# Second attention stage: per-image means moved to a different PSUM tensor and slot, normalisation reordered on the vector engine, loop peeling adjusted

A Trainium2 kernel in raw Bass, reviewed for correctness before it was run.

## The reference

~~~python
import numpy as np
import jax
import jax.numpy as jnp
def _softmax(x, axis=-1):
    return jax.nn.softmax(x, axis=axis)
def _gelu(x):
    return jax.nn.gelu(x, approximate=True)
def _silu(x):
    return jax.nn.silu(x)
def _sigmoid(x):
    return jax.nn.sigmoid(x)
def _layernorm(x, axis=-1, eps=1e-05):
    m = jnp.mean(x, axis=axis, keepdims=True)
    v = jnp.var(x, axis=axis, keepdims=True)
    return (x - m) / jnp.sqrt(v + eps)
def _scatter_add(tgt, idx, src, axis=0):
    return tgt.at[idx].add(src)
def _segment_sum(src, seg, n):
    return jax.ops.segment_sum(src, seg, n)
kernel_name = 'mk_vit_tower_postln_d1_tok_img768_r4_3446f7'
def setup_inputs(seed: int=0):
    np.random.seed(seed)
    _w = jnp.asarray
    def _rec_inputs():
        import jax
        import jax.numpy as jnp
        _rk = jax.random.key(seed)
        x = -0.00040386 + 0.999972 * jax.random.normal(jax.random.fold_in(_rk, 1), (64, 3, 128, 128), jnp.float32)
        return x
    x = _rec_inputs()
    def _L0_tok_setup():
        import jax, jax.numpy as jnp
        import numpy as np
        P = 16
        WIN = 64
        NH = 12
        def _layernorm(x, g, b, eps=1e-05):
            m = x.mean(-1, keepdims=True)
            v = ((x - m) ** 2).mean(-1, keepdims=True)
            return (x - m) * jax.lax.rsqrt(v + eps) * g + b
        def _sinusoidal_pe(n, d):
            pos = jnp.arange(n, dtype=jnp.float32)[:, None]
            i = jnp.arange(d // 2, dtype=jnp.float32)[None, :]
            ang = pos / jnp.power(10000.0, 2.0 * i / d)
            pe = jnp.zeros((n, d), jnp.float32)
            pe = pe.at[:, 0::2].set(jnp.sin(ang)).at[:, 1::2].set(jnp.cos(ang))
            return pe
        key = jax.random.key(seed)
        ks = jax.random.split(key, 8)
        B, C, H, W, D, F = (16, 3, 128, 128, 192, 768)
        s = lambda k, shape: jax.random.normal(k, shape, jnp.float32) * 0.02
        return {'input': jax.random.normal(ks[0], (B, C, H, W), jnp.float32), 'patch_w': s(ks[1], (D, C, P, P)), 'patch_b': jnp.zeros((D,), jnp.float32), 'ln_g': jnp.ones((D,), jnp.float32), 'ln_b': jnp.zeros((D,), jnp.float32), 'qkv_w': s(ks[2], (D, 3 * D)), 'qkv_b': jnp.zeros((3 * D,), jnp.float32), 'proj_w': s(ks[3], (D, D)), 'proj_b': jnp.zeros((D,), jnp.float32), 'ff1_w': s(ks[4], (D, F)), 'ff1_b': jnp.zeros((F,), jnp.float32), 'ff2_w': s(ks[5], (F, D)), 'ff2_b': jnp.zeros((D,), jnp.float32)}
    _L0_tok_all = _L0_tok_setup()
    _L0_tok_in = {k: v for k, v in _L0_tok_all.items() if k in ('patch_w', 'patch_b', 'ln_g', 'ln_b', 'qkv_w', 'qkv_b', 'proj_w', 'proj_b', 'ff1_w', 'ff1_b', 'ff2_w', 'ff2_b')}
    del _L0_tok_all
    def _L0_attn_setup():
        import jax, jax.numpy as jnp
        import numpy as np
        N_HEADS = 12
        key = jax.random.key(seed)
        ks = jax.random.split(key, 5)
        B, N, D = (16, 256, 192)
        x = jax.random.normal(ks[0], (B, N, D), dtype=jnp.float32)
        w_qkv = jax.random.normal(ks[1], (D, 3 * D), dtype=jnp.float32) * D ** (-0.5)
        b_qkv = jax.random.normal(ks[2], (3 * D,), dtype=jnp.float32) * 0.02
        w_proj = jax.random.normal(ks[3], (D, D), dtype=jnp.float32) * D ** (-0.5)
        b_proj = jax.random.normal(ks[4], (D,), dtype=jnp.float32) * 0.02
        return {'x': x, 'w_qkv': w_qkv, 'b_qkv': b_qkv, 'w_proj': w_proj, 'b_proj': b_proj}
    _L0_attn_all = _L0_attn_setup()
    _L0_attn_in = {k: v for k, v in _L0_attn_all.items() if k in ('w_qkv', 'b_qkv', 'w_proj', 'b_proj')}
    del _L0_attn_all
    def _L0_ffn_setup():
        import jax, jax.numpy as jnp
        import numpy as np
        B, T, H, F, E = (128, 32, 192, 768, 3)
        key = jax.random.key(seed)
        ks = jax.random.split(key, 4)
        s = 0.02
        return {'x': jax.random.normal(ks[0], (B, T, H), jnp.float32), 'Wg': jax.random.normal(ks[1], (E, H), jnp.float32) * s, 'W1': jax.random.normal(ks[2], (E, H, F), jnp.float32) * s, 'b1': jnp.zeros((E, F), jnp.float32), 'W2': jax.random.normal(ks[3], (E, F, H), jnp.float32) * s, 'b2': jnp.zeros((E, H), jnp.float32)}
    _L0_ffn_all = _L0_ffn_setup()
    _L0_ffn_in = {k: v for k, v in _L0_ffn_all.items() if k in ('Wg', 'W1', 'b1', 'W2', 'b2')}
    del _L0_ffn_all
    return {'x': x, 'L0_tok_patch_w': _L0_tok_in['patch_w'], 'L0_tok_patch_b': _L0_tok_in['patch_b'], 'L0_tok_ln_g': _L0_tok_in['ln_g'], 'L0_tok_ln_b': _L0_tok_in['ln_b'], 'L0_tok_qkv_w': _L0_tok_in['qkv_w'], 'L0_tok_qkv_b': _L0_tok_in['qkv_b'], 'L0_tok_proj_w': _L0_tok_in['proj_w'], 'L0_tok_proj_b': _L0_tok_in['proj_b'], 'L0_tok_ff1_w': _L0_tok_in['ff1_w'], 'L0_tok_ff1_b': _L0_tok_in['ff1_b'], 'L0_tok_ff2_w': _L0_tok_in['ff2_w'], 'L0_tok_ff2_b': _L0_tok_in['ff2_b'], 'L0_attn_w_qkv': _L0_attn_in['w_qkv'], 'L0_attn_b_qkv': _L0_attn_in['b_qkv'], 'L0_attn_w_proj': _L0_attn_in['w_proj'], 'L0_attn_b_proj': _L0_attn_in['b_proj'], 'L0_ffn_Wg': _L0_ffn_in['Wg'], 'L0_ffn_W1': _L0_ffn_in['W1'], 'L0_ffn_b1': _L0_ffn_in['b1'], 'L0_ffn_W2': _L0_ffn_in['W2'], 'L0_ffn_b2': _L0_ffn_in['b2']}
def reference(x, L0_tok_patch_w, L0_tok_patch_b, L0_tok_ln_g, L0_tok_ln_b, L0_tok_qkv_w, L0_tok_qkv_b, L0_tok_proj_w, L0_tok_proj_b, L0_tok_ff1_w, L0_tok_ff1_b, L0_tok_ff2_w, L0_tok_ff2_b, L0_attn_w_qkv, L0_attn_b_qkv, L0_attn_w_proj, L0_attn_b_proj, L0_ffn_Wg, L0_ffn_W1, L0_ffn_b1, L0_ffn_W2, L0_ffn_b2):
    import jax
    import jax.numpy as jnp
    def _L0_tok_ref(input, patch_w, patch_b, ln_g, ln_b, qkv_w, qkv_b, proj_w, proj_b, ff1_w, ff1_b, ff2_w, ff2_b):
        import jax, jax.numpy as jnp
        import numpy as np
        P = 16
        WIN = 64
        NH = 12
        def _layernorm(x, g, b, eps=1e-05):
            m = x.mean(-1, keepdims=True)
            v = ((x - m) ** 2).mean(-1, keepdims=True)
            return (x - m) * jax.lax.rsqrt(v + eps) * g + b
        def _sinusoidal_pe(n, d):
            pos = jnp.arange(n, dtype=jnp.float32)[:, None]
            i = jnp.arange(d // 2, dtype=jnp.float32)[None, :]
            ang = pos / jnp.power(10000.0, 2.0 * i / d)
            pe = jnp.zeros((n, d), jnp.float32)
            pe = pe.at[:, 0::2].set(jnp.sin(ang)).at[:, 1::2].set(jnp.cos(ang))
            return pe
        B, C, H, W = input.shape
        D = patch_w.shape[0]
        dh = D // NH
        xp = input.reshape(B, C, H // P, P, W // P, P)
        x = jnp.einsum('bchpwq,dcpq->bhwd', xp, patch_w) + patch_b
        x = x.reshape(B, -1, D)
        x = _layernorm(x, ln_g, ln_b)
        N = x.shape[1]
        x = x + _sinusoidal_pe(N, D)
        def ff(y):
            return jax.nn.gelu(y @ ff1_w + ff1_b) @ ff2_w + ff2_b
        def sparse_attn(y):
            nW = N // WIN
            qkv = (y @ qkv_w + qkv_b).reshape(B, nW, WIN, 3, NH, dh)
            q, k, v = (qkv[:, :, :, 0], qkv[:, :, :, 1], qkv[:, :, :, 2])
            scores = jnp.einsum('bwqhd,bwkhd->bwhqk', q, k) * dh ** (-0.5)
            a = jax.nn.softmax(scores, axis=-1)
            o = jnp.einsum('bwhqk,bwkhd->bwqhd', a, v).reshape(B, N, D)
            return o @ proj_w + proj_b
        identity = x
        x = ff(x)
        x = sparse_attn(x)
        x = x + identity
        identity = x
        x = ff(x)
        x = x + identity
        return x
    def _L0_attn_ref(x, w_qkv, b_qkv, w_proj, b_proj):
        import jax, jax.numpy as jnp
        import numpy as np
        N_HEADS = 12
        B, N, D = x.shape
        H = N_HEADS
        hd = D // H
        scale = hd ** (-0.5)
        qkv = x @ w_qkv + b_qkv
        qkv = qkv.reshape(B, N, 3, H, hd)
        qkv = jnp.transpose(qkv, (2, 0, 3, 1, 4))
        q, k, v = (qkv[0], qkv[1], qkv[2])
        scores = jnp.einsum('bhqd,bhkd->bhqk', q, k) * scale
        attn = jax.nn.softmax(scores, axis=-1)
        out = jnp.einsum('bhqk,bhkd->bhqd', attn, v)
        out = jnp.transpose(out, (0, 2, 1, 3)).reshape(B, N, D)
        return out @ w_proj + b_proj
    def _L0_ffn_ref(x, Wg, W1, b1, W2, b2):
        import jax, jax.numpy as jnp
        import numpy as np
        B, T, H, F, E = (128, 32, 192, 768, 3)
        scores = jax.nn.softmax(jnp.mean(x, axis=1) @ Wg.T, axis=-1)
        _, idx = jax.lax.top_k(scores, 1)
        sel = idx[:, 0]
        h = jax.nn.gelu(jnp.einsum('bth,ehf->betf', x, W1) + b1[None, :, None, :], approximate=False)
        y = jnp.einsum('betf,efh->beth', h, W2) + b2[None, :, None, :]
        w = scores * jax.nn.one_hot(sel, E, dtype=scores.dtype)
        out = jnp.einsum('beth,be->bth', y, w)
        return out
    h = _L0_tok_ref(x, L0_tok_patch_w, L0_tok_patch_b, L0_tok_ln_g, L0_tok_ln_b, L0_tok_qkv_w, L0_tok_qkv_b, L0_tok_proj_w, L0_tok_proj_b, L0_tok_ff1_w, L0_tok_ff1_b, L0_tok_ff2_w, L0_tok_ff2_b)
    h = _layernorm(h + _L0_attn_ref(h, L0_attn_w_qkv, L0_attn_b_qkv, L0_attn_w_proj, L0_attn_b_proj), axis=-1)
    h = _layernorm(h + _L0_ffn_ref(h, L0_ffn_Wg, L0_ffn_W1, L0_ffn_b1, L0_ffn_W2, L0_ffn_b2), axis=-1)
    return h
_drawn_inputs = setup_inputs
def setup_inputs(seed=0):
    import zlib
    import numpy as np
    out = dict(_drawn_inputs(seed))
    spreads = {'L0_tok_patch_b': (0.0, 0.1),
     'L0_tok_ln_g': (1.0, 0.2),
     'L0_tok_ln_b': (0.0, 0.1),
     'L0_tok_qkv_b': (0.0, 0.3),
     'L0_tok_proj_b': (0.0, 0.1),
     'L0_tok_ff1_b': (0.0, 0.1),
     'L0_tok_ff2_b': (0.0, 0.1),
     'L0_ffn_b1': (0.0, 0.66),
     'L0_ffn_b2': (0.0, 0.1)}
    factors = {'L0_tok_qkv_w': 5.885, 'L0_attn_b_qkv': 3.542, 'L0_attn_b_proj': 4.035}
    for name, (base, spread) in spreads.items():
        noise = np.random.default_rng([zlib.crc32(name.encode()), seed]).standard_normal(out[name].shape)
        drawn = base * np.exp(spread * noise) if base else spread * noise
        out[name] = jnp.asarray(drawn.astype(out[name].dtype))
    for name, factor in factors.items():
        out[name] = (out[name] * factor).astype(out[name].dtype)
    return out
~~~

## The kernel before

This version passed the check below.

Parts that the change does not touch are left out, as marked.

~~~python
from contextlib import ExitStack
import numpy as np
import concourse.bass as bass
from concourse import mybir
F32 = mybir.dt.float32
F32R = mybir.dt.float32r
BF16 = mybir.dt.bfloat16
F16 = mybir.dt.float16
I32 = mybir.dt.int32
ACT = mybir.ActivationFunctionType
ALU = mybir.AluOpType
AX = mybir.AxisListType
P = 128
IMGS, TOK = 64, 64
D, FF, NH, DH = 192, 768, 12, 16
FA, FB = 128, 64
TILE = 512
NT = IMGS * TOK // TILE
BLK = TILE // P
NC = FF // P
PC = 3 * 16 * 16 // P
EPS = 1e-5
NE = 3
GRP = TILE // TOK
NB = IMGS // GRP + NE - 1
SLOTS = NB * GRP
W_FF = NC * 4 * P
W_MOE = 2 * FF + NC * D
W1C = 2 * (2 * FF) + NC
W2C = 2 * NC * D + D
SC = NH * TOK
HP = NH // 2
HA = FA // DH
HBN = NH - HA
VW = 2 * DH + 2
# ... lines 36 to 64 left out
class Memory:
# ... lines 66 to 73 left out
    def sb(self, name, shape, dt):
        return self.ctx.enter_context(self.nc.sbuf_tensor(f"{self.stage}_{name}", shape, dt))
    def ps(self, name, shape, dt=F32):
        return self.ctx.enter_context(self.nc.psum_tensor(f"{self.stage}_{name}", shape, dt))
    def sem(self, name):
        self.semaphores.append(self.nc.alloc_semaphore(f"{self.stage}_{name}"))
# ... lines 80 to 247 left out
def ff_stage(nc, stored, name, state_in, state_out, w_ff, b_ff, ident_d, residual, operands=None, experts=None):
    LAG, HB = 3, 4
    RING = 6
    with ExitStack() as ctx:
# ... lines 252 to 281 left out
        CH = W_FF // NC
# ... lines 283 to 295 left out
        with nc.Block() as block:
# ... lines 297 to 337 left out
            def _(pool):
# ... lines 339 to 350 left out
                def store(t, u):
# ... lines 352 to 357 left out
                    pool.wait_ge(s_ol, 2 * t + 2)
                    pool.dma_start(state_out[:, :, bass.ds(t * TILE, TILE)], out[:, u].bitcast(F32)).then_inc(s_st[u], 16)
                tiles(pool, store, NT - 1)
                for s in s_st:
                    pool.wait_ge(s, 16 * NT // 2)
            @block.scalar
            def _(act):
# ... lines 365 to 368 left out
                def finish(t, u):
                    act.wait_ge(s_ff2, NC * t + NC)
                    need(act, s_st[u], 8 * (t - u))
                    nc.scalar.activation(out[:, u, 0], acc[u][0][:], ACT.Identity, bias=bias[:, NC:NC + 1]).then_inc(s_oh, 1)
                    nc.scalar.activation(out[:, u, 2], acc[u][1][:], ACT.Identity, bias=bias[:, NC + 1:]).then_inc(s_oh, 1)
                def body(t, u):
                    if isinstance(t, int) and t == NT:
# ... lines 376 to 391 left out
            def _(dve):
                for f in range(NC):
                    dve.wait_ge(s_wh, f + 1)
                    nc.vector.tensor_tensor(chunk(wl, f), chunk(wraw, f), chunk(wh, f).bitcast(F32), ALU.subtract).then_inc(s_wl, 1)
                dve.wait_ge(s_idl, 16)
                dve.wait_ge(s_bias, 16)
                nc.vector.tensor_copy(ident[:].rearrange("p k c -> p (k c)"), idraw[:]).then_inc(s_id, 1)
                def finish(t, u):
                    dve.wait_ge(s_oh, 2 * t + 1)
                    nc.vector.scalar_tensor_tensor(out=out[:, u, 1], in0=acc[u][0][:], scalar=bias[:, NC:NC + 1],
                                                   in1=out[:, u, 0].bitcast(F32), op0=ALU.add,
                                                   op1=ALU.subtract).then_inc(s_ol, 1)
                    dve.wait_ge(s_oh, 2 * t + 2)
                    low = out[FB:P, u, 2]
                    nc.vector.scalar_tensor_tensor(out=low, in0=acc[u][1][FB:P], scalar=bias[FB:P, NC + 1:],
                                                   in1=low.bitcast(F32), op0=ALU.add, op1=ALU.subtract).then_inc(s_ol, 1)
                def body(t, u):
                    if isinstance(t, int) and t == NT:
                        return finish(t - 1, 1 - u)
                    for f in range(NC):
# ... lines 412 to 416 left out
                        nc.vector.tensor_tensor(gl[:, n % RING], g[:, n % HB], gh[:, n % RING].bitcast(F32),
                                                ALU.subtract).then_inc(s_gl, 1)
                        if f == LAG + 1 and not (isinstance(t, int) and t == 0):
                            finish(t - 1, 1 - u)
# ... lines 421 to 461 left out
def att_stage(nc, stored, name, state_in, state_res, w_att, cols_d, ident_d, state_out=None, rows_d=None, sel_d=None,
              hidden=None, means=None, operands=None):
    normed = state_out is None
    WP = D if normed else 2 * P
    WQ = 4 * P + D
    LASTS = NT * BLK
    with ExitStack() as ctx:
# ... lines 469 to 526 left out
        WK, WV, WO = weights(0), weights(4 * P), weights(WQ)
        cuts = (0, 2 * P, 4 * P, WQ, WQ + WP)
        WCH = len(cuts) - 1
# ... lines 530 to 547 left out
        with nc.Block() as block:
            @block.sync
            def _(sp):
# ... lines 551 to 555 left out
                if normed:
                    sp.dma_start(rows[:], rows_d).then_inc(s_c, 16)
                    sp.dma_start(sel[:], sel_d).then_inc(s_c, 16)
                sp.dma_start(x[:, 1].bitcast(F32), state_in[:, :, TILE:2 * TILE]).then_inc(s_x[1], 16)
                sp.dma_start(res[:, 0].bitcast(F32), state_res[:, :, 0:TILE]).then_inc(s_res[0], 16)
# ... lines 561 to 575 left out
                def body(t, u):
                    last = isinstance(t, int) and t >= NT - 1
                    if not last:
# ... lines 579 to 581 left out
                        sp.dma_start(res[:, 1 - u].bitcast(F32),
                                     state_res[:, :, bass.ds((t + 1) * TILE, TILE)]).then_inc(s_res[1 - u], 16)
                def load_x(t, u):
                    sp.wait_ge(s_v, 2 * (t - 1))
                    sp.dma_start(x[:, u].bitcast(F32), state_in[:, :, bass.ds(t * TILE, TILE)]).then_inc(s_x[u], 16)
                place(0, 0, 0)
                place(0, 0, 1)
# ... lines 589 to 598 left out
            def _(pool):
                if normed:
                    nc.gpsimd.memset(half[:], -0.5).then_inc(s_half, 1)
                    pool.wait_ge(s_half, 1)
                def slot(t, u, j):
                    n = BLK * t + j
                    with_norm = normed and not (isinstance(n, int) and not 4 <= n < LASTS + 4)
                    if with_norm:
                        pool.wait_ge(s_ve, n - 3)
                        nc.gpsimd.tensor_tensor(rstd[:], ve[:], half[:], ALU.pow).then_inc(s_rt, 1)
                    if not (isinstance(t, int) and t >= NT):
                        pool.wait_ge(s_eh, n + 1)
                        need(pool, s_t, n - 1)
                        nc.gpsimd.tensor_tensor(el[:, j % 2], ee[:, j % 2], eh[:, j % 2], ALU.subtract).then_inc(s_el, 1)
                    if with_norm:
                        pool.wait_ge(s_oh, n - 3)
                        pool.dma_start(hidden[bass.ds((n - 4) * P, P), :], out[:, j % 2]).then_inc(s_st[j % 2], 16)
                    if j == 0 and out_of(t, j) is not None:
                        pool.wait_ge(s_oh, 2 * (t - 1))
                        pool.wait_ge(s_ol, 2 * (t - 1))
                        pool.dma_start(state_out[:, :, bass.ds((t - 2) * TILE, TILE)], out[:, 0].bitcast(F32)).then_inc(s_st[0], 16)
                tiles(pool, lambda t, u: [slot(t, u, j) for j in range(BLK)], NT, 1 if normed else 2)
                if not normed:
                    slot(NT + 1, (NT + 1) % 2, 0)
                if normed:
                    pool.wait_ge(s_st[0], 16 * LASTS // 2)
                    pool.wait_ge(s_st[1], 16 * LASTS // 2)
                else:
                    pool.wait_ge(s_st[0], 16 * NT)
            @block.scalar
            def _(act):
                act.wait_ge(s_w, 16)
                for k in range(WCH):
                    nc.scalar.copy(part(wh, k), part(wraw, k)).then_inc(s_wh, 1)
                act.wait_ge(s_c, 80 if normed else 48)
                nc.scalar.copy(idr[:].rearrange("p a b -> p (a b)"), idraw).then_inc(s_id, 1)
                nc.scalar.copy(idh[:], idf[:]).then_inc(s_id, 1)
                def project(t, u, j):
                    act.wait_ge(s_qk, 4 * t + j + 1)
                    b = cols[:, j:j + 1]
# ... lines 639 to 642 left out
                    else:
                        need(act, s_sc, BLK * (t - 1))
                        dst = q[:, u, 2 * (j - 2)].rearrange("p (s n) -> p s n", n=P)[:, :, 0:TOK]
                        src = pq[:].rearrange("p (s n) -> p s n", n=TOK)
                        nc.scalar.activation(dst, src, ACT.Identity, bias=b).then_inc(s_qkh, 1)
                def value_first(t, u, v):
                    k = 2 * t + v
# ... lines 650 to 652 left out
                    need(act, s_vpa, 2 * k)
                    nc.scalar.copy(vt[:, :, 0], src).then_inc(s_va, 1)
                def value_second(t, u, v):
                    act.wait_ge(s_vr, 2 * t + v + 1)
# ... lines 657 to 665 left out
                def place_v(copy, u, v, par, i):
                    src = vt[TOK * i:TOK * i + TOK].rearrange("p b t (h c d) -> p (b t) h c d", c=2, d=DH)[:, :, :, par]
                    dst = vb[TOK * par:TOK * par + TOK, u, i, 6 * v:6 * v + 6, :, DH * par:DH * par + DH]
                    return copy(dst, src)
                def slot(t, u, j):
                    n = BLK * t + j
                    if not (isinstance(n, int) and not 3 <= n < LASTS + 3):
# ... lines 673 to 683 left out
                    if not (isinstance(t, int) and t >= NT):
                        act.wait_ge(s_sub, n + 1)
                        need(act, s_el, n - 1)
                        nc.scalar.activation(ee[:, j % 2], es[:], ACT.Exp, scale=DH ** -0.5).then_inc(s_ex, 1)
# ... lines 688 to 691 left out
                    if made is not None:
# ... lines 693 to 695 left out
                        a = 0 if j == 3 else 1
                        nc.scalar.activation(out[:, 0, 2 * a], pp[:], ACT.Identity, bias=cols[:, 6 + a:7 + a]).then_inc(s_oh, 1)
                    if not (isinstance(n, int) and not 2 <= n < LASTS + 2):
                        act.wait_ge(s_nm, 2 * (n - 1))
                        nc.scalar.copy(o[:, D:], o[:, FA:D]).then_inc(s_dup, 1)
                    if not (isinstance(n, int) and not 1 <= n < LASTS + 1):
                        act.wait_ge(s_t, n)
                        need(act, s_pv, n - 2)
                        nc.scalar.copy(et[:, (j + 1) % 2, 1], pt[:, 1, 0:SC]).then_inc(s_tl, 1)
                    if of:
                        value_third(*of)
                    if not (isinstance(t, int) and t >= NT - 1) and j % 2:
                        value_first(t + 1, 1 - u, j // 2)
                for j in range(BLK):
                    project(0, 0, j)
                    if j % 2:
                        value_first(0, 0, j // 2)
                        value_second(0, 0, j // 2)
                        value_third(0, 0, j // 2)
                tiles(act, lambda t, u: [slot(t, u, j) for j in range(BLK)], NT, 1 if normed else 2)
                if not normed:
                    slot(NT + 1, (NT + 1) % 2, 0)
            @block.vector
            def _(dve):
                for k in range(WCH):
                    dve.wait_ge(s_wh, k + 1)
                    nc.vector.tensor_tensor(part(wl, k), part(wraw, k), part(wh, k).bitcast(F32), ALU.subtract).then_inc(s_wl, 1)
                def project(t, u, j):
                    dve.wait_ge(s_qkh, 4 * t + j + 1)
                    b = cols[:, j:j + 1]
                    if j < 2:
                        if j == 0:
                            for unit in range(2):
                                need(dve, s_kb[unit], 16 * 16 * (t - 1))
                        nc.vector.scalar_tensor_tensor(out=ks[:, u, j, 1], in0=pq[:], scalar=b,
                                                       in1=ks[:, u, j, 0].bitcast(F32), op0=ALU.add,
                                                       op1=ALU.subtract).then_inc(s_qkl, 1)
                        return
                    r = slice(0, P) if j == 2 else slice(FB, P)
# ... lines 735 to 738 left out
                    nc.vector.scalar_tensor_tensor(out=lo, in0=src, scalar=cols[r, j:j + 1], in1=hi.bitcast(F32),
                                                   op0=ALU.add, op1=ALU.subtract).then_inc(s_qkl, 1)
                def rest(t, u, v):
                    k = 2 * t + v
                    src = pv[:, 0:2 * D].rearrange("p (b d) -> p b d", b=2)
                    dve.wait_ge(s_va, k + 1)
                    nc.vector.tensor_tensor(vr[:, 0], src, vt[:, :, 0], ALU.subtract).then_inc(s_vr, 1)
                def second_rest(t, u, v):
                    dve.wait_ge(s_vb2, 2 * t + v + 1)
                    nc.vector.tensor_tensor(vr[:, 1], vr[:, 0], vt[:, :, 1], ALU.subtract).then_inc(s_vr2, 1)
                def place_values(t, u, v):
                    k = 2 * t + v
                    dve.wait_ge(s_vc, k + 1)
                    need(dve, s_pv, BLK * (t - 1))
                    for i in range(2):
                        src = vt[TOK * i:TOK * i + TOK].rearrange("p b t (h c d) -> p (b t) h c d", c=2, d=DH)[:, :, :, 0]
                        dst = vb[0:TOK, u, i, 6 * v:6 * v + 6, :, 0:DH]
                        nc.vector.tensor_copy(dst, src).then_inc(s_vpd, 1)
                def slot(t, u, j):
                    n = BLK * t + j
# ... lines 759 to 763 left out
                    if not (isinstance(n, int) and not 3 <= n < LASTS + 3):
# ... lines 765 to 767 left out
                        nc.vector.scalar_tensor_tensor(out=ot[:, ou, 1, at], in0=po[:, 0:P], scalar=cols[:, 4:5],
                                                       in1=ot[:, ou, 0, at].bitcast(F32), op0=ALU.add,
                                                       op1=ALU.subtract).then_inc(s_otl, 1)
                        low = ot[FB:P, ou, 2, at]
                        nc.vector.scalar_tensor_tensor(out=low, in0=po[FB:P, P:2 * P], scalar=cols[FB:P, 5:6],
                                                       in1=low.bitcast(F32), op0=ALU.add,
                                                       op1=ALU.subtract).then_inc(s_otl, 1)
                    if not (isinstance(t, int) and t >= NT):
                        dve.wait_ge(s_mx, n + 1)
                        need(dve, s_ex, n)
                        nc.vector.tensor_tensor(es[:].rearrange("p (h k) -> p h k", h=NH), s3,
                                                mx[:].unsqueeze(2).broadcast_to([P, NH, TOK]), ALU.subtract).then_inc(s_sub, 1)
                    of = value_of(t, u, j)
                    if of:
# ... lines 782 to 785 left out
                    if made is not None:
                        a = 0 if j == 3 else 1
                        dve.wait_ge(s_oh, made + 1)
                        r, c = (slice(FB, P), 2) if a else (slice(0, P), 1)
                        nc.vector.scalar_tensor_tensor(out=out[r, 0, c], in0=pp[r], scalar=cols[r, 6 + a:7 + a],
                                                       in1=out[r, 0, 2 * a].bitcast(F32), op0=ALU.add,
                                                       op1=ALU.subtract).then_inc(s_ol, 1)
                    with_norm = normed and not (isinstance(n, int) and not 4 <= n < LASTS + 4)
                    c = n - 3
                    if with_norm:
                        dve.wait_ge(s_pj, c)
                        nc.vector.tensor_tensor(y[:], pp[:, 0:D], rows[:], ALU.add).then_inc(s_y, 1)
                        dve.wait_ge(s_y, c)
                        nc.vector.bn_stats(st[:], y[:]).then_inc(s_bs, 1)
                        dve.wait_ge(s_bs, c)
                        nc.vector.memset(mark[:], 0.0)
                        nc.vector.bn_aggr(mv[:], st[:]).then_inc(s_ag, 1)
                        dve.wait_ge(s_ag, c)
                        nc.vector.tensor_scalar(ve[:], mv[:, 1:2], EPS, None, ALU.add).then_inc(s_ve, 1)
                    if not (isinstance(n, int) and not 2 <= n < LASTS + 2):
                        dve.wait_ge(s_pv, n - 1)
                        need(dve, s_ot, n - 2)
                        for i in range(2):
                            r = slice(TOK * i, TOK * i + TOK)
                            pr = po[r, 0:HP * 2 * VW].rearrange("p (h i w) -> p h i w", h=HP, i=2)[:, :, i]
                            nc.vector.reciprocal(rs[r].rearrange("p (h c) -> p h c", c=2), pr[:, :, 2 * DH:]).then_inc(s_rc, 1)
                        for i in range(2):
                            r = slice(TOK * i, TOK * i + TOK)
                            pr = po[r, 0:HP * 2 * VW].rearrange("p (h i w) -> p h i w", h=HP, i=2)[:, :, i]
                            dve.wait_ge(s_rc, 2 * (n - 2) + i + 1)
                            nc.vector.tensor_tensor(o[r, 0:D].rearrange("p (h c d) -> p h c d", h=HP, c=2),
                                                    pr[:, :, 0:2 * DH].rearrange("p h (c d) -> p h c d", c=2),
                                                    rs[r].rearrange("p (h c) -> p h c", c=2).unsqueeze(3).broadcast_to([TOK, HP, 2, DH]),
                                                    ALU.mult).then_inc(s_nm, 1)
                    if not (isinstance(n, int) and not 1 <= n < LASTS + 1):
                        dve.wait_ge(s_t, n)
                        need(dve, s_pv, n - 2)
                        nc.vector.tensor_copy(et[:, (j + 1) % 2, 0], pt[:, 0, 0:SC]).then_inc(s_th, 1)
                    if of:
                        place_values(*of)
                    if not (isinstance(t, int) and t >= NT - 1) and j % 2:
                        rest(t + 1, 1 - u, j // 2)
                    if with_norm:
                        dve.wait_ge(s_rt, c)
                        need(dve, s_mm, c - 1)
                        need(dve, s_st[j % 2], 8 * (n - 4 - j % 2))
                        nc.vector.tensor_scalar(out[:, j % 2], y[:], mv[:, 0:1], rstd[:], ALU.subtract,
                                                ALU.mult).then_inc(s_oh, 1)
                for j in range(BLK):
                    project(0, 0, j)
                    if j % 2:
                        rest(0, 0, j // 2)
                        second_rest(0, 0, j // 2)
                        place_values(0, 0, j // 2)
                dve.wait_ge(s_c, 80 if normed else 48)
                tiles(dve, lambda t, u: [slot(t, u, j) for j in range(BLK)], NT, 1 if normed else 2)
                if not normed:
                    slot(NT + 1, (NT + 1) % 2, 0)
                if normed:
                    dve.wait_ge(s_mm, LASTS)
                    nc.vector.tensor_copy(means[:, 0:IMGS], pp[:, 2 * P:2 * P + IMGS]).then_inc(s_me, 1)
                    nc.vector.tensor_copy(means[0:FB, IMGS:2 * IMGS], pp[0:FB, 3 * P:3 * P + IMGS]).then_inc(s_me, 1)
            @block.tensor
            def _(pe):
                def project(t, u, j):
                    xs = (x[:, u, 0], x[:, u, 1], x[:, u, 2])
                    if j == 0:
                        need(pe, s_x[u], 8 * (t - u) + 16)
                    need(pe, s_qkl, 4 * t + j)
                    product_fm(nc, pq[:], WK, slice(P * j, P * j + P), xs).then_inc(s_qk, 1)
                    if j % 2:
                        v = j // 2
                        need(pe, s_vr, 2 * t + v)
                        for b in range(2):
                            at = slice(P * (2 * v + b), P * (2 * v + b) + P)
                            last = product_tm(nc, pv[:, D * b:D * b + D], tuple(k[:, at] for k in xs), WV, slice(0, D))
                        last.then_inc(s_v, 1)
                def scores(t, u, j):
                    n = BLK * t + j
                    unit, g = j // 2, j % 2
                    pe.wait_ge(s_kb[unit], 16 * 16 * (t + 1))
                    pe.wait_ge(s_qkl, 4 * t + 4)
                    need(pe, s_sub, n)
                    for a in range(2):
                        kb = (kbA, kbB)[a]
                        o_ = sc[:, 0:HA * TOK] if a == 0 else sc[:, HA * TOK:SC]
                        for i in range(2):
                            at = slice(P * g + TOK * i, P * g + TOK * i + TOK)
                            kh, kl = kb[:, unit, 0, :, at], kb[:, unit, 1, :, at]
                            own = slice(P * (2 * j + i) - TOK * i, P * (2 * j + i) - TOK * i + P)
                            if a == 0:
                                qh, ql = q[:, u, 0, own], q[:, u, 1, own]
                                nc.tensor.matmul(o_, qh, kh, start=i == 0, stop=False)
                                nc.tensor.matmul(o_, qh, kl, start=False, stop=False)
                                last = nc.tensor.matmul(o_, ql, kh, start=False, stop=i == 1)
                            else:
                                qb = q[:, u, 2, own]
                                nc.tensor.matmul(o_, qb, kh, start=i == 0, stop=False)
                                last = nc.tensor.matmul(o_, qb, kl, start=False, stop=i == 1)
                    last.then_inc(s_sc, 1)
                def slot(t, u, j):
                    n = BLK * t + j
                    if not (isinstance(t, int) and t >= NT):
                        scores(t, u, j)
                    if not (isinstance(n, int) and not 3 <= n < LASTS + 3):
                        pe.wait_ge(s_nm, 2 * (n - 2))
                        pe.wait_ge(s_dup, n - 2)
                        for k in range(2):
                            last = nc.tensor.transpose(po[:, P * k:P * k + P], o[:, P * k:P * k + P], idf[:])
                        last.then_inc(s_ot, 1)
                    if not (isinstance(t, int) and t >= NT - 1):
                        project(t + 1, 1 - u, j)
                    if not (isinstance(n, int) and not 2 <= n < LASTS + 2):
                        jj, uu = (j - 2) % 4, u if j >= 2 else 1 - u
                        pe.wait_ge(s_th, n - 1)
                        pe.wait_ge(s_tl, n - 1)
                        need(pe, s_otl, 2 * (n - 2))
                        if jj == 0 or jj == 2:
                            tt = (t if j >= 2 else t - 1)
                            pe.wait_ge(s_vpa, 4 * tt + 2 * (jj // 2) + 2)
                            pe.wait_ge(s_vpd, 4 * tt + 2 * (jj // 2) + 2)
# ... lines 907 to 916 left out
                        need(pe, s_tl, n - 1)
                        for e, src in ((0, eh), (1, el)):
                            for hp in range(HP):
                                last = nc.tensor.transpose(pt[:, e, P * hp:P * hp + P], src[:, (j + 1) % 2, P * hp:P * hp + P], idh[:])
                        last.then_inc(s_t, 1)
                    if not normed and j >= 2 and not at_start(t):
                        a, uu = j - 2, 1 - u
                        pe.wait_ge(s_otl, 2 * BLK * t)
                        need(pe, s_ol, 2 * (t - 1) + a)
                        if a == 0:
                            need(pe, s_res[uu], 8 * (t - 1 - uu) + 16)
                        product_fm(nc, pp[:], WO, slice(P * a, P * a + P), (ot[:, uu, 0], ot[:, uu, 1], ot[:, uu, 2]), last=False)
                        if a == 0:
                            nc.tensor.matmul(pp[:], idr[:, 0], res[:, uu, 0], start=False, stop=False)
                            nc.tensor.matmul(pp[:], idr[:, 0], res[:, uu, 1], start=False, stop=True).then_inc(s_pj, 1)
                        else:
                            nc.tensor.matmul(pp[:], idr[:, 1], res[:, uu, 2], start=False, stop=True).then_inc(s_pj, 1)
                    if normed:
                        if not (isinstance(n, int) and not 4 <= n < LASTS + 4):
                            pe.wait_ge(s_oh, n - 3)
                            src = out[:, (j - 4) % 2]
                            c = 2 * (n - 4)
                            nc.tensor.matmul(pp[:, bass.ds(2 * P + c, 2)], src[:, 0:P], sel[:], start=True, stop=True)
                            nc.tensor.matmul(pp[0:FB, bass.ds(3 * P + c, 2)], src[:, P:D], sel[:], start=True,
                                             stop=True).then_inc(s_mm, 1)
                        if not (isinstance(n, int) and not 3 <= n < LASTS + 3):
                            uu, at = (u if j == 3 else 1 - u), slice(P * ((j + 1) % 4), P * ((j + 1) % 4) + P)
                            pe.wait_ge(s_otl, 2 * (n - 2))
                            need(pe, s_y, n - 3)
                            if j == 3:
                                need(pe, s_res[uu], 8 * (t - uu) + 16)
                            product_tm(nc, pp[:, 0:D], tuple(ot[:, uu, k, at] for k in range(3)), WO, slice(0, D), last=False)
                            nc.tensor.matmul(pp[:, 0:D], res[:, uu, 0, at], idr[:, 0], start=False, stop=False)
                            nc.tensor.matmul(pp[:, 0:D], res[:, uu, 1, at], idr[:, 0], start=False, stop=False)
                            nc.tensor.matmul(pp[:, 0:D], res[:, uu, 2, at], idr[:, 1], start=False, stop=True).then_inc(s_pj, 1)
                for j in range(BLK):
                    pe.wait_ge(s_wl, (1, 3, 3, 3)[j])
                    project(0, 0, j)
                pe.wait_ge(s_wl, WCH)
                pe.wait_ge(s_id, 2)
                tiles(pe, lambda t, u: [slot(t, u, j) for j in range(BLK)], NT, 1 if normed else 2)
def route_stage(nc, means, wg_d, consts_d, hidden, lists, weights):
    with ExitStack() as ctx:
        m = Memory(nc, ctx, "ro")
        wg = m.sb("wg", [P, 2, NE], F32)
        C = m.sb("consts", [P, 3 * P + SLOTS], F32)
        ones = m.sb("ones", [TOK, P], F32)
        zero = m.sb("zero", [TOK, D], F32)
        s1 = m.sb("s1", [TOK, 32], F32)
        e3 = m.sb("e3", [TOK, 8, NE], F32)
        cnt = m.sb("cnt", [P, 4, NE], F32)
        gt = m.sb("gt", [P, NE, 8], F32)
        pm = m.sb("pm", [TOK, 2, SLOTS], F32)
        row = m.sb("row", [1, 4, SLOTS], F32)
        ps = m.ps("ps", [P, TILE])
        pr = m.ps("pr", [P, TILE])
        s_ld, s_d, s_p, s_e, s_z = m.sem("loaded"), m.sem("dve_step"), m.sem("product"), m.sem("exp"), m.sem("zeros_stored")
        before, image = C[0:IMGS, 0:IMGS], C[0:IMGS, IMGS:IMGS + 1]
        thresholds = C[:, P:P + 8]
        slots = C[:, 3 * P:3 * P + SLOTS]
        prob, onehot = e3[:, 2], e3[:, 5]
        with nc.Block() as block:
            @block.sync
            def _(sp):
                sp.dma_start(wg[:], wg_d).then_inc(s_ld, 16)
                sp.dma_start(C[:], consts_d).then_inc(s_ld, 16)
                sp.wait_ge(s_d, 2)
                sp.dma_start(hidden[IMGS * TOK:], zero[:]).then_inc(s_z, 16)
                sp.wait_ge(s_z, 16)
            @block.scalar
# ... lines 987 to 1043 left out
            def _(pe):
                pe.wait_ge(s_ld, 32)
                nc.tensor.matmul(ps[0:IMGS, 0:NE], means[:, 0:IMGS], wg[:, 0], start=True, stop=False)
                nc.tensor.matmul(ps[0:IMGS, 0:NE], means[0:FB, IMGS:2 * IMGS], wg[0:FB, 1], start=False, stop=True).then_inc(s_p, 1)
                pe.wait_ge(s_d, 14)
                nc.tensor.matmul(ps[:, P:P + NE], ones[:], onehot, start=True, stop=True)
                nc.tensor.matmul(ps[0:IMGS, 2 * P:2 * P + NE], before, onehot, start=True, stop=True).then_inc(s_p, 1)
                pe.wait_ge(s_d, 25)
                nc.tensor.matmul(pr[0:1, 0:SLOTS], image, pm[:, 0], start=True, stop=True)
                nc.tensor.matmul(pr[0:1, P:P + SLOTS], ones[:, 0:1], pm[:, 0], start=True, stop=True)
                nc.tensor.matmul(pr[:, 2 * P:2 * P + SLOTS], ones[:], pm[:, 1], start=True, stop=True).then_inc(s_p, 1)
def moe_stage(nc, stored, hidden, lists, weights, first, second, ident_d, out_d):
    UN = 4
    HB, AB, RING = 3, 3, 2 * NC
    with ExitStack() as ctx:
# ... lines 1059 to 1102 left out
        with nc.Block() as block:
            @block.sync
            def _(sp):
# ... lines 1106 to 1108 left out
                def load(b, r):
                    u = r % 2
                    for s in range(GRP):
# ... lines 1112 to 1114 left out
                        sp.dma_start(xt[TOK * (s % 2):TOK * (s % 2) + TOK, r, s // 2, 0:D],
                                     hidden[bass.ds(rows, TOK), :]).then_inc(s_x[r], 16)
                    e = entry(sp, 2 * SLOTS + b, NE - 1)
                    need(sp, s_g, NC * (b - 1))
                    sp.dma_start(w1[:, u].bitcast(F32), first[:, bass.ds(e * W1C, W1C)]).then_inc(s_w1[u], 16)
                def load2(b, r):
                    u = r % 2
                    e = entry(sp, 2 * SLOTS + b, NE - 1)
                    need(sp, s_ya, BLK * (b - 1))
                    sp.dma_start(w2[:, u].bitcast(F32), second[:, bass.ds(e * W2C, W2C)]).then_inc(s_w2[u], 16)
                def body(b, r):
                    if not final(b):
# ... lines 1127 to 1132 left out
            def _(pool):
                nc.gpsimd.memset(half[:], -0.5).then_inc(s_half, 1)
                pool.wait_ge(s_half, 1)
                def body(b, r):
# ... lines 1137 to 1139 left out
                    pool.wait_ge(s_ve, p + 1)
                    nc.gpsimd.tensor_tensor(rstd[:], ve[:], half[:], ALU.pow).then_inc(s_rt, 1)
                    for j in range(BLK):
                        for i in range(2):
                            rows = pool.value_load(lists[0:1, bass.ds(SLOTS + GRP * p + 2 * j + i, 1)], min_val=0,
                                                   max_val=(IMGS + SLOTS - 1) * TOK)
                            if i == 0:
                                pool.wait_ge(s_o, BLK * p + j + 1 + BLK)
                            pool.dma_start(out_d[bass.ds(rows, TOK), :], out[TOK * i:TOK * i + TOK, u, j]).then_inc(s_st[u], 16)
                blocks(pool, body)
                for s in s_st:
# ... lines 1151 to 1179 left out
            def _(dve):
                def ready(b, r):
                    u = r % 2
                    dve.wait_ge(s_xh, 2 * b + 1)
                    nc.vector.tensor_tensor(xs[:, u, 1], tr[:, 0], xs[:, u, 0].bitcast(F32), ALU.subtract).then_inc(s_xl, 1)
                    dve.wait_ge(s_xh, 2 * b + 2)
                    low = xs[FB:P, u, 2]
                    nc.vector.tensor_tensor(low, tr[FB:P, 1], low.bitcast(F32), ALU.subtract).then_inc(s_xl, 1)
                def finish(b, r):
                    u = r % 2
                    nc.vector.tensor_copy(wc[:], weights[:, bass.ds(BLK * b, BLK)]).then_inc(s_wc, 1)
                    dve.wait_ge(s_wc, b + 1)
                    for j in range(BLK):
# ... lines 1193 to 1197 left out
                        nc.vector.scalar_tensor_tensor(out=yb[:, j], in0=ya[:], scalar=wc[:, j:j + 1], in1=xt[:, r, j, 0:D],
                                                       op0=ALU.mult, op1=ALU.add).then_inc(s_yb, 1)
                        dve.wait_ge(s_yb, c)
                        nc.vector.bn_stats(st[:], yb[:, j]).then_inc(s_bs, 1)
                        dve.wait_ge(s_bs, c)
                        nc.vector.memset(mark[:], 0.0)
                        nc.vector.bn_aggr(mv[:, j], st[:]).then_inc(s_ag, 1)
                    dve.wait_ge(s_ag, BLK * b + BLK)
                    nc.vector.tensor_scalar(ve[:], mv[:, :, 1], EPS, None, ALU.add).then_inc(s_ve, 1)
                    dve.wait_ge(s_rt, b + 1)
                    need(dve, s_st[u], 8 * GRP * (b - u))
                    for j in range(BLK):
                        nc.vector.tensor_scalar(out[:, u, j], yb[:, j], mv[:, j, 0:1], rstd[:, j:j + 1], ALU.subtract,
                                                ALU.mult).then_inc(s_o, 1)
                def body(b, r):
                    u = r % 2
# ... lines 1214 to 1284 left out
def lay_out(**a):
# ... lines 1286 to 1294 left out
    out["ident"] = np.concatenate([eye, np.tile(np.eye(FB, dtype=np.float32), (2, 2))], 1)
# ... lines 1296 to 1310 left out
    tm[:, 1, P:] = np.tile(np.eye(FB, dtype=np.float32), (2, 1))
# ... lines 1312 to 1328 left out
def build(nc, arrays, debug=False, upto=9):
    ins = {k: nc.dram_tensor(k, v.shape, mybir.dt.from_np(v.dtype), kind="ExternalInput").ap() for k, v in arrays.items()}
    kind = "ExternalOutput" if debug else "Internal"
    T = IMGS * TOK
    x0, y, x2, x3 = (nc.dram_tensor(n, (P, 3, T), F32, kind=kind).ap() for n in ("x0", "y", "x2", "x3"))
    h = nc.dram_tensor("h", (T + TOK, D), F32, kind=kind).ap()
    idf = ins["ident"][:, 0:P]
    first = nc.dram_tensor("expert_first", (P, NE * W1C), F32, kind="Internal").ap()
    second = nc.dram_tensor("expert_second", (P, NE * W2C), F32, kind="Internal").ap()
    out = nc.dram_tensor("out", ((IMGS + SLOTS) * TOK, D), F32, kind="ExternalOutput").ap()
    stored = [[nc.alloc_semaphore(f"stored{k}{i}") for i in range(2)] for k in range(6)]
    with (
        nc.sbuf_tensor("means", [P, 2 * IMGS], F32) as means,
        nc.sbuf_tensor("lists", [1, 2 * SLOTS + NB], I32) as lists,
        nc.sbuf_tensor("weights", [P, SLOTS // 2], F32) as weights,
    ):
        patch_stage(nc, stored[0], ins["patches"], ins["w_patch"], ins["rows"], idf, x0)
        with (
            nc.sbuf_tensor("q", [P, 2, 3, GRP * P], F32R) as q,
            nc.sbuf_tensor("kbA", [P, 2, 2, HA, 2 * P], F32R) as kbA,
            nc.sbuf_tensor("kbB", [P, 2, 2, HBN, 2 * P], F32R) as kbB,
            nc.sbuf_tensor("vb", [P, 2, 2, BLK * 3, HP, VW], BF16) as vb,
# ... lines 1351 to 1371 left out
~~~

## The change

The normalised attention stage computes per-image means on the tensor engine by multiplying each finished block with `sel`. The change takes those small matmuls out of the `pp` bank, runs them at the head of the next slot, and stores their results in the columns of `sc` beyond the scores. The vector engine now normalises a block before it copies the transposed weights, so its result is ready when the tensor engine opens the next slot. Two tiles instead of one are peeled at the front so that the first mean falls in static code, and one extra call after the loop handles the last block.

~~~diff
--- before.py
+++ after.py
@@ -616,9 +616,9 @@
                     if j == 0 and out_of(t, j) is not None:
                         pool.wait_ge(s_oh, 2 * (t - 1))
                         pool.wait_ge(s_ol, 2 * (t - 1))
                         pool.dma_start(state_out[:, :, bass.ds((t - 2) * TILE, TILE)], out[:, 0].bitcast(F32)).then_inc(s_st[0], 16)
-                tiles(pool, lambda t, u: [slot(t, u, j) for j in range(BLK)], NT, 1 if normed else 2)
+                tiles(pool, lambda t, u: [slot(t, u, j) for j in range(BLK)], NT, 2)
                 if not normed:
                     slot(NT + 1, (NT + 1) % 2, 0)
                 if normed:
                     pool.wait_ge(s_st[0], 16 * LASTS // 2)
@@ -711,9 +711,9 @@
                     if j % 2:
                         value_first(0, 0, j // 2)
                         value_second(0, 0, j // 2)
                         value_third(0, 0, j // 2)
-                tiles(act, lambda t, u: [slot(t, u, j) for j in range(BLK)], NT, 1 if normed else 2)
+                tiles(act, lambda t, u: [slot(t, u, j) for j in range(BLK)], NT, 2)
                 if not normed:
                     slot(NT + 1, (NT + 1) % 2, 0)
             @block.vector
             def _(dve):
@@ -816,36 +816,36 @@
                             nc.vector.tensor_tensor(o[r, 0:D].rearrange("p (h c d) -> p h c d", h=HP, c=2),
                                                     pr[:, :, 0:2 * DH].rearrange("p h (c d) -> p h c d", c=2),
                                                     rs[r].rearrange("p (h c) -> p h c", c=2).unsqueeze(3).broadcast_to([TOK, HP, 2, DH]),
                                                     ALU.mult).then_inc(s_nm, 1)
+                    if with_norm:
+                        dve.wait_ge(s_rt, c)
+                        need(dve, s_mm, c - 1)
+                        need(dve, s_st[j % 2], 8 * (n - 4 - j % 2))
+                        nc.vector.tensor_scalar(out[:, j % 2], y[:], mv[:, 0:1], rstd[:], ALU.subtract,
+                                                ALU.mult).then_inc(s_oh, 1)
                     if not (isinstance(n, int) and not 1 <= n < LASTS + 1):
                         dve.wait_ge(s_t, n)
                         need(dve, s_pv, n - 2)
                         nc.vector.tensor_copy(et[:, (j + 1) % 2, 0], pt[:, 0, 0:SC]).then_inc(s_th, 1)
                     if of:
                         place_values(*of)
                     if not (isinstance(t, int) and t >= NT - 1) and j % 2:
                         rest(t + 1, 1 - u, j // 2)
-                    if with_norm:
-                        dve.wait_ge(s_rt, c)
-                        need(dve, s_mm, c - 1)
-                        need(dve, s_st[j % 2], 8 * (n - 4 - j % 2))
-                        nc.vector.tensor_scalar(out[:, j % 2], y[:], mv[:, 0:1], rstd[:], ALU.subtract,
-                                                ALU.mult).then_inc(s_oh, 1)
                 for j in range(BLK):
                     project(0, 0, j)
                     if j % 2:
                         rest(0, 0, j // 2)
                         second_rest(0, 0, j // 2)
                         place_values(0, 0, j // 2)
                 dve.wait_ge(s_c, 80 if normed else 48)
-                tiles(dve, lambda t, u: [slot(t, u, j) for j in range(BLK)], NT, 1 if normed else 2)
+                tiles(dve, lambda t, u: [slot(t, u, j) for j in range(BLK)], NT, 2)
                 if not normed:
                     slot(NT + 1, (NT + 1) % 2, 0)
                 if normed:
                     dve.wait_ge(s_mm, LASTS)
-                    nc.vector.tensor_copy(means[:, 0:IMGS], pp[:, 2 * P:2 * P + IMGS]).then_inc(s_me, 1)
-                    nc.vector.tensor_copy(means[0:FB, IMGS:2 * IMGS], pp[0:FB, 3 * P:3 * P + IMGS]).then_inc(s_me, 1)
+                    nc.vector.tensor_copy(means[:, 0:IMGS], sc[:, SC:SC + IMGS]).then_inc(s_me, 1)
+                    nc.vector.tensor_copy(means[0:FB, IMGS:2 * IMGS], sc[0:FB, SC + IMGS:SC + 2 * IMGS]).then_inc(s_me, 1)
             @block.tensor
             def _(pe):
                 def project(t, u, j):
                     xs = (x[:, u, 0], x[:, u, 1], x[:, u, 2])
@@ -882,10 +882,20 @@
                                 qb = q[:, u, 2, own]
                                 nc.tensor.matmul(o_, qb, kh, start=i == 0, stop=False)
                                 last = nc.tensor.matmul(o_, qb, kl, start=False, stop=i == 1)
                     last.then_inc(s_sc, 1)
+                def image_means(n, j):
+                    need(pe, s_sub, n if not (isinstance(n, int) and n > LASTS) else LASTS)
+                    pe.wait_ge(s_oh, n - 4)
+                    src = out[:, (j - 1) % 2]
+                    c = SC + 2 * (n - 5)
+                    nc.tensor.matmul(sc[:, bass.ds(c, 2)], src[:, 0:P], sel[:], start=True, stop=True)
+                    nc.tensor.matmul(sc[0:FB, bass.ds(c + IMGS, 2)], src[:, P:D], sel[:], start=True,
+                                     stop=True).then_inc(s_mm, 1)
                 def slot(t, u, j):
                     n = BLK * t + j
+                    if normed and not (isinstance(n, int) and n < 5):
+                        image_means(n, j)
                     if not (isinstance(t, int) and t >= NT):
                         scores(t, u, j)
                     if not (isinstance(n, int) and not 3 <= n < LASTS + 3):
                         pe.wait_ge(s_nm, 2 * (n - 2))
@@ -931,15 +941,8 @@
                             nc.tensor.matmul(pp[:], idr[:, 0], res[:, uu, 1], start=False, stop=True).then_inc(s_pj, 1)
                         else:
                             nc.tensor.matmul(pp[:], idr[:, 1], res[:, uu, 2], start=False, stop=True).then_inc(s_pj, 1)
                     if normed:
-                        if not (isinstance(n, int) and not 4 <= n < LASTS + 4):
-                            pe.wait_ge(s_oh, n - 3)
-                            src = out[:, (j - 4) % 2]
-                            c = 2 * (n - 4)
-                            nc.tensor.matmul(pp[:, bass.ds(2 * P + c, 2)], src[:, 0:P], sel[:], start=True, stop=True)
-                            nc.tensor.matmul(pp[0:FB, bass.ds(3 * P + c, 2)], src[:, P:D], sel[:], start=True,
-                                             stop=True).then_inc(s_mm, 1)
                         if not (isinstance(n, int) and not 3 <= n < LASTS + 3):
                             uu, at = (u if j == 3 else 1 - u), slice(P * ((j + 1) % 4), P * ((j + 1) % 4) + P)
                             pe.wait_ge(s_otl, 2 * (n - 2))
                             need(pe, s_y, n - 3)
@@ -953,9 +956,11 @@
                     pe.wait_ge(s_wl, (1, 3, 3, 3)[j])
                     project(0, 0, j)
                 pe.wait_ge(s_wl, WCH)
                 pe.wait_ge(s_id, 2)
-                tiles(pe, lambda t, u: [slot(t, u, j) for j in range(BLK)], NT, 1 if normed else 2)
+                tiles(pe, lambda t, u: [slot(t, u, j) for j in range(BLK)], NT, 2)
+                if normed:
+                    image_means(LASTS + 4, 0)
 def route_stage(nc, means, wg_d, consts_d, hidden, lists, weights):
     with ExitStack() as ctx:
         m = Memory(nc, ctx, "ro")
         wg = m.sb("wg", [P, 2, NE], F32)
~~~

## The check

The check is the build for the chip, then a run in the instruction-level simulator with its race detector on. The run must end, and the outputs must be finite and agree with the reference within bounds. The ways it can end:

A. it passes
B. a data race: two accesses to the same memory (SBUF, PSUM or DRAM) that nothing orders, a PSUM bank conflict among them
C. a semaphore race: a wait that different increments can meet, or an increment or clear that is not ordered with a wait and can change what the wait sees
D. deadlock or hang: instructions wait on each other for ever, whether the build finds the cycle, the simulator stops, or the run times out
E. NaN or inf turns up in an output or on the way
F. wrong values: finite, but they differ from the reference by more than the check allows
G. a read of memory that was never written or still holds another tile's data, or an access out of bounds
H. the build refuses the kernel: no space, an operand or instruction that the hardware rules do not allow, or a check of the builder such as low-precision accumulation
I. the chip stops the program with an error

## The review, before the run

Constants: NT = 8, BLK = 4, LASTS = 32, SC = 768, IMGS = 64. In the normed stage slots run n = 0..35.

**Counts of `s_mm` and `s_oh`.**
- The vector engine normalises block n-4 in slot n, for n = 4..35, leaving `s_oh` = n-3.
- `image_means` runs for n = 5..35 inside `slot`, plus `image_means(LASTS + 4, 0)`. That is 32 calls on blocks n-5 = 0..31.
- It waits `pe.wait_ge(s_oh, n - 4)`, which is slot n-1's normalisation. The last call needs 32, which slot 35 provides.
- The buffer `out[:, (j - 1) % 2]` has the parity of slot n-1. For the extra call, j = 0 gives buffer 1, and slot 35 has j = 3.
- The final `dve.wait_ge(s_mm, LASTS)` matches 32 increments.

**Reuse of `out`.** Slot n overwrites the buffer of slot n-2, whose mean is taken in tensor slot n-1 (`s_mm` = n-5). `need(dve, s_mm, c - 1)` asks for n-4, one more than necessary. It is met by the call at the head of tensor slot n. The store wait, 8*(n-4-j%2), is 0, 0, 16, 16 for n = 4..7, which is correct.

**Deadlock.**
- Slot n's normalisation now needs the tensor engine to have opened slot n. That call needs only `s_oh` n-4 and `s_sub` n, both from vector slot n-1.
- Tensor slot n-1 ends on `s_y` n-4 and `s_otl` 2(n-3). Vector slot n-1 produces both before its normalisation.
- The normalisation also needs `s_rt`, issued first in GpSimd's slot n. GpSimd's slot n-1 ends on the previous `s_oh`.
- Nothing the normalisation waits for needs `s_th` of the same slot, so moving it ahead of that copy closes no cycle.
- In the tail, n = 32..35, no scores are computed. The `s_sub` wait is capped at LASTS, its final value.

**PSUM `sc`.**
- Scores use columns 0:512 and 512:768. Means use 768:832 and 832:896, in the same bank as the second score group.
- `need(pe, s_sub, n ...)` holds the mean write until slot n-1's scores have been read. The vector engine's next read waits for `s_sc`, raised by a later matmul on the same in-order engine. No bank conflict follows.
- The score group opens and closes inside `scores`, so no mean matmul falls between its start and its accumulations.
- The group's `start=True` clears written bits over the bank but leaves data, as the Trainium skill's PSUM page states. Earlier mean columns therefore survive. The old code relied on the same property in `pp`, beside `product_tm`.
- Each mean is one matmul with start and stop, so stale bits do not matter.

**`pp`.** Only the projection writes it now. It is still guarded by `need(pe, s_y, n - 3)` and read after `s_pj`. Removing the mean matmuls takes away an `s_oh` wait, but no `pp` access depended on it.

**`rstd`, `mv`, `y`.** GpSimd rewrites `rstd` after `s_ve` of the next slot, and after its own `s_oh` wait in the previous one. `mv` and `y` are rewritten only by the same engine in the next slot. The `s_ag` wait still precedes the normalisation.

**Peeling.** With one peeled tile a dynamic t would start at 1 and include n = 4, which would index block -1. Two peeled tiles make t = 1 static, and `n < 5` removes n = 4. The other attention stage already runs the same four engines with 2 and NT. The parity terms, such as `8 * (t - uu) + 16`, hold for t = 1.

**Indices and initialisation.** The copies into `means` use the columns written: all 64 per half, with rows 0:FB for the second half. `sel` is loaded before any `s_oh`, through the vector engine's `s_c` wait of 80.

**Least trust.** The declaration of `sc` is not shown, and the new columns need at least 896. The explicit end in `sc[:, HA * TOK:SC]` suggests a tensor wider than SC, most likely two full banks of 1024 columns. A second, smaller doubt is the register-held offset into a tensor that spans two banks. The two-column output still lies wholly in the second bank.

Chances: A 86%, B 3%, C 1%, D 3%, E 1%, F 2%, G 2%, H 2%, I 0%.

Forecast: A

## The result

The version failed with a data race.

~~~text
RaceCondition: Single-core race (core 0)
WRITE(at2_y) without proper synchronization with prior op READ(at2_y) which is DVE instruction #1410, but this WRITE is only synchronized with DVE instructions through #1409.
Prior Instruction I-9147 : DVE TensorScalarPtr wait:S[stored40]>=240 out=[dt.float32@at2_out_set:[[384, 128], [1, 192]]] in=[dt.float32@at2_y_set:[[192, 128], [1, 192]], dt.float32@at2_mv_set:[[2, 128], [1, 1]], dt.float32@at2_rstd_set:[[1, 128], [1, 1]]] op0=AluOpType.subtract reverse0=False op1=AluOpType.mult reverse1=False apply_transpose=False is_tensor_scalar_addr=False is_scalar_tensor_tensor=False is_tensor_tensor_scan=False negate_second_output=False  update:S[at2_out_hi]++1
Current Instruction I-9149 : DVE TensorTensor wait:S[at2_projected]>=32 out=[dt.float32@at2_y_set:[[192, 128], [1, 192]]] in=[dt.float32@at2_pp_set:[[512, 128], [1, 192]], dt.float32@at2_rows_set:[[192, 128], [1, 192]]] op=AluOpType.add  update:S[at2_y]++1
~~~

## The repair

A later version passed the same check. Against the failing version:

~~~diff
--- before.py
+++ after.py
@@ -787,18 +787,19 @@
                         a = 0 if j == 3 else 1
                         dve.wait_ge(s_oh, made + 1)
                         r, c = (slice(FB, P), 2) if a else (slice(0, P), 1)
                         nc.vector.scalar_tensor_tensor(out=out[r, 0, c], in0=pp[r], scalar=cols[r, 6 + a:7 + a],
                                                        in1=out[r, 0, 2 * a].bitcast(F32), op0=ALU.add,
                                                        op1=ALU.subtract).then_inc(s_ol, 1)
                     with_norm = normed and not (isinstance(n, int) and not 4 <= n < LASTS + 4)
                     c = n - 3
                     if with_norm:
+                        need(dve, s_oh, c - 1)
                         dve.wait_ge(s_pj, c)
                         nc.vector.tensor_tensor(y[:], pp[:, 0:D], rows[:], ALU.add).then_inc(s_y, 1)
                         dve.wait_ge(s_y, c)
                         nc.vector.bn_stats(st[:], y[:]).then_inc(s_bs, 1)
                         dve.wait_ge(s_bs, c)
                         nc.vector.memset(mark[:], 0.0)
                         nc.vector.bn_aggr(mv[:], st[:]).then_inc(s_ag, 1)
                         dve.wait_ge(s_ag, c)
                         nc.vector.tensor_scalar(ve[:], mv[:, 1:2], EPS, None, ALU.add).then_inc(s_ve, 1)
~~~

## Why

**The fault.** The scratch tile `y` is rewritten by one vector-engine instruction while nothing proves that the previous slot's vector-engine read of it has finished. The writer is `nc.vector.tensor_tensor(y[:], pp[:, 0:D], rows[:], ALU.add)`. The reader is the normalisation `nc.vector.tensor_scalar(out[:, j % 2], y[:], ...)`.

**Which trip.**
- The current instruction waits for `at2_projected` >= 32. From `dve.wait_ge(s_pj, c)` with c = n - 3, that is slot n = 35.
- The prior one waits for `stored40` >= 240. From `8 * (n - 4 - j % 2)` with n = 34 and j = 2, that is 8 * 30 = 240, so slot 34.

**What ordered them before.** In tensor slot n the mean matmuls stood ahead of the projection and began with `pe.wait_ge(s_oh, n - 3)`, which is slot n's normalisation. The projection then raised `s_pj` to n - 2, and vector slot n + 1 waited for that value before its add. For n = 34 the chain was: normalisation, `s_oh` 31, mean matmuls, projection, `s_pj` 32, add.

**What the change left.** `image_means(n, j)` waits only for `s_oh` >= n - 4. The projection of tensor slot 34 now follows `s_oh` 30, so `s_pj` 32 no longer implies the normalisation of slot 34. That projection also waits for `s_y` 31 and `s_otl` 64, and both come before that normalisation.

The strongest remaining proof is the normalisation's own wait for `s_rt` >= 31, which GpSimd raises after `pool.wait_ge(s_ve, n - 3)`. It covers the write of `ve`. In slot 34 the `2 <= n < LASTS + 2` part is not emitted, so nothing shown stands between the `ve` write and the normalisation. This fits "through #1409" against #1410.

**Why only the last slot.**
- In slots up to 31, tensor slot n runs `image_means` and then `scores`, and the vector engine works on those scores before its add.
- In slots up to 34 the transposes that raise `s_ot` come after `image_means`. The vector engine's `ot` writes depend on them before the add.
- Slot 35 has neither (`t >= NT`, and `3 <= n < LASTS + 3` is false), so the only printed wait ahead of the add in that slot is on `s_pj` 32.
- `need(dve, s_mm, c - 1)` does carry the needed order, but it stands after the add.

Some of the vector engine's waits for scores and transposes lie in lines left out, so this account of the earlier slots rests partly on data dependence. The single report at slot 35 agrees with it.

**The repair.** `need(dve, s_oh, c - 1)` before the add asks for 31 when c = 32. The slot-34 normalisation raises `s_oh` to exactly 31 on completion. This is a real wait for the reader's completion, so it restores the lost order and does more than quiet the check. It cannot deadlock, because the increment comes from an earlier instruction of the same queue. By the account above it is redundant in earlier slots.

**Unrelated lines.** The columns `SC:SC + 2 * IMGS` of `sc`, the two peeled tiles and the final `image_means(LASTS + 4, 0)` stand unchanged in the version that passed. Moving the normalisation ahead of the `et` copy plays no part either: neither slot 34 nor slot 35 emits that copy. `mv` and `st` are covered in slot 35 by `dve.wait_ge(s_y, c)` and `dve.wait_ge(s_bs, c)`, which wait for instructions later than #1410.

## On a chip

Nothing shown settles whether this would corrupt `y` on a chip. The Trainium skill's page "VectorE: DVE Perf Modes" says that the pipeline drain is no data-visibility fence and measures stale data for a same-engine read after write, but it gives no measurement for a write after a read, which is the case here. The ordering is missing in the code, while the harm is not demonstrated.

## The review in hindsight

The review closed the right buffer with the wrong argument: "`mv` and `y` are rewritten only by the same engine in the next slot." It assumed that program order on the vector engine orders a later write after an earlier read. The printed code hints otherwise: it puts `dve.wait_ge(s_y, c)` directly after the add on the same engine, and `s_bs` and `s_ag` waits follow the same habit, though all three guard a read after a write.

The second step was "Removing the mean matmuls takes away an `s_oh` wait, but no `pp` access depended on it." Only `pp` was tested against the removed wait. Following `s_oh` n - 3 through the projection's `s_pj` n - 2 to the next slot's add would have shown that it also protected `y`.

Repeating that for n = 35, where scores and transposes are absent, leaves only `s_pj` 32. That in turn reaches back only to `s_oh` 30, while slot 34's normalisation is number 31. All of the lines named here are printed, though five at the head of the vector engine's slot (759 to 763) are not.

The counts of `s_mm` and `s_oh`, the parity of `out` and the peeling were worked out correctly. The place of least trust, the width of `sc`, was not the trouble, since the repaired version passes with the same columns.

## What to carry to other kernels

When a change removes or weakens a wait on another engine, list every buffer that the wait ordered through later semaphores, including buffers private to one engine. Do not close a same-engine reuse on the vector engine with program order alone: find the wait or explicit drain that proves the earlier instruction finished. Repeat the trace in the drain slots of a pipeline, where work that supplied ordering by accident is no longer emitted.
